# A change to a kernel

A Trainium2 kernel in raw Bass for eight cores. Each change is traced through the code before it is run; then its result is given, and at the end why.

## The inputs

From the reference program:

~~~python
kernel_name = 'mk_prb_d2_jaxref_r8_d1d3a8'
~~~

The reference program's inputs, by name, type and shape, before any split over the cores:

~~~text
L0_attn_x: float32 [4, 1024, 128]
L0_attn_WQ: float32 [128, 128]
L0_attn_WK: float32 [128, 128]
L0_attn_WO: float32 [128, 128]
L0_attn_Winv: float32 [128, 128]
L0_attn_U_b: float32 [128, 64]
L0_attn_V_b: float32 [128, 64]
L0_attn_W_b: float32 [128, 64]
L0_attn_bias_b: float32 [128]
L0_attn_U_t: float32 [128, 64]
L0_attn_V_t: float32 [128, 64]
L0_attn_W_t: float32 [128, 64]
L0_attn_X_t: float32 [128, 64]
L0_attn_bias_t: float32 [128]
L0_attn_alpha_bi: float32 []
L0_attn_alpha_tri: float32 []
L0_ffn_W1: float32 [8, 128, 512]
L0_ffn_b1: float32 [8, 512]
L0_ffn_W2: float32 [8, 256, 128]
L0_ffn_b2: float32 [8, 128]
L0_ffn_Wr: float32 [128, 8]
L0_ffn_br: float32 [8]
L1_attn_c_attn_w: float32 [128, 384]
L1_attn_c_attn_b: float32 [384]
L1_attn_c_proj_w: float32 [128, 128]
L1_attn_c_proj_b: float32 [128]
L1_ffn_w_freq_real: float32 [128, 128]
L1_ffn_w_freq_imag: float32 [128, 128]
L1_ffn_bias: float32 [128]
~~~

## The kernel

This version passes the check below. Parts that the changes do not touch are left out, as marked.

~~~python
from contextlib import ExitStack
import numpy as np
import concourse.bass as bass
from concourse import mybir
F32 = mybir.dt.float32
F32R = mybir.dt.float32r
ALU = mybir.AluOpType
ACT = mybir.ActivationFunctionType
AX = mybir.AxisListType
B, T, D, R = 4, 1024, 128, 64
E, HF = 8, 256
NH, HD = 16, 8
ST = 4
# ... lines 14 to 17 left out
HALVES = N_CORES // B
P = 128
OWN = T // HALVES
NO = OWN // P
NG = OWN // ST
NTL = NO + 1
# ... lines 24 to 31 stand in the diff
SCALE = float(np.float32(1) / np.sqrt(np.float32(HD)))
LN1 = (slice(0, 3), slice(3, NX))
KW = 2 * NG + P
HG = 4
# ... lines 36 to 38 left out
PARTS = ("local", "own", "other")
EARLY = dict(ident=P, Wr=E, br=E, desc=E, flag=1, nflag=1, otherm=1, low=2)
PACK0 = dict(Winv=D, WO=D, WQ=D, WK=D, vb=3 * R, wb=3 * R, ub=2 * R, ut=R, xt=R, bias_b=1, bias_t=1, al_bi=1,
             al_tri=1, al_rows=1, b1=2 * HF // P * E)
PACK1 = dict(wrep=2 * NH * 32, wv=D, wf=2 * D, dft=3 * D, cproj=D, bqk=2 * HG, bv=D)
def columns(pack):
    at, out = 0, {}
    for name, n in pack.items():
        out[name] = slice(at, at + n)
        at += n
    return out, at
class Chain:
    def __init__(self, eng, sem):
        self.eng, self.sem, self.n = eng, sem, 0
    def __call__(self, ins):
        self.n += 1
        ins.then_inc(self.sem, 1)
        self.eng.wait_ge(self.sem, self.n)
# ... lines 57 to 102 left out
DVE_PIECE = PIECE[0, 2]
# ... lines 104 to 117 left out
        self.before = dict.fromkeys("VKANMSPOTYUF", 0)
# ... lines 119 to 123 left out
        return sum(self.before[k] for k in MISC)
# ... lines 125 to 130 left out
def build(nc, a, out):
    with ExitStack() as ctx:
        def sb(name, shape, dt=F32):
            return ctx.enter_context(nc.sbuf_tensor(name, shape, dt))
        def sem(name):
            return ctx.enter_context(nc.semaphore(name))
        banks = ctx.enter_context(nc.psum_tensor("banks", [P, 8, 512], F32))
        bank = [banks[:, i, :] for i in range(8)]
        (early_at, early_n), (pack0_at, pack0_n), (pack1_at, pack1_n) = columns(EARLY), columns(PACK0), columns(PACK1)
        x = sb("x_tok", [P, NX, D])
        early, pack0, pack1 = sb("early", [P, early_n]), sb("pack0", [P, pack0_n]), sb("pack1", [P, pack1_n])
        experts = sb("experts", [P, E, 2 * HF + 2 * D])
        bias2, rcount = sb("bias2", [2, 2 * D]), sb("rcount", [P, TOK])
        e_ = {k: early[:, v] for k, v in early_at.items()}
        w = {k: pack0[:, v] for k, v in pack0_at.items()}
        w1 = {k: pack1[:, v] for k, v in pack1_at.items()}
        ident = e_["ident"]
        b1 = w["b1"].rearrange("p (k e) -> p k e", e=E)
        stats, ln = sb("stats", [P, NX, 6]), sb("ln", [P, 7, NX])
        moments = sb("moments", [P, NX, 2])
        power, warm = sb("power", [P, NX]), sb("warm", [P, 1])
        xst, gsum = sb("xst", [P, NX, D]), sb("gsum", [P, 3, D])
        ones = sb("ones", [P, 512])
        xnT, z, zs = sb("xnT", [P, TOK]), sb("z", [P, TOK]), sb("zs", [P, TOK])
        carry = sb("carry", [P, 2])
        xh, xl = sb("xh", [P, TOK], F32R), sb("xl", [P, TOK], F32R)
        W1s = sb("W1s", [P, 2 * E, 2 * HF], F32R)
        KE = GH * TOK // (2 * HF)
        W1h, W1l = ([W1s[:, (k * KE + e) if e < KE else 2 * KE + k * (E - KE) + e - KE, :] for e in range(E)]
                    for k in range(2))
        LQ, LK, UB, UTb = sb("LQ", [P, 3 * R]), sb("LK", [P, 4 * R]), sb("UB", [P, D]), sb("UTb", [R + E + 1, D])
        woT, bb = sb("woT", [P, D]), sb("bb", [P, 2])
        lg, gt, gs = sb("lg", [P, NTL, E]), sb("gt", [P, 3, NTL, E]), sb("gs", [P, 4, NTL])
        w9 = sb("w9", [P, NTL, E + 1])
        CW = max(hi - lo for lo, hi in CHUNKS) * P
        sa, sB, sc, tc = sb("sa", [P, CW]), sb("sB", [P, CW]), sb("sc", [R, CW]), sb("tc", [R, CW])
        triw = sb("triw", [R + E + 1, TOK])
        UT, b2a, tri, w9T = UTb[0:R, :], UTb[R:, :], triw[0:R, :], triw[R:, :]
        sil, actT = sb("sil", [P, 2, CW]), sb("actT", [P, 2, 2, CW])
        identr = sb("identr", [P, P], F32R)
        xn2, xn2T = sb("xn2", [P, NTL, D]), sb("xn2T", [P, TOK])
        xn2h, xn2l = sb("xn2h", [P, TOK], F32R), sb("xn2l", [P, TOK], F32R)
# ... lines 173 to 177 left out
        mstr, mloc = sb("mstr", [P, OWN]), sb("mloc", [P, P])
        mstr_r, mloc_r = sb("mstr_r", [P, OWN], F32R), sb("mloc_r", [P, P], F32R)
# ... lines 180 to 185 left out
        qs, ks, qm = sb("qs", [P, HG, OWN], F32R), sb("ks", [P, 2, TOK], F32R), sb("qm", [P, 2, PW], F32R)
        kz0 = sb("kz", [P, GH, TOK], F32R)
# ... lines 188 to 192 left out
        free = experts[:, :, :].rearrange("p e n -> p (e n)")
        pT = free[:, 0:8 * 512].rearrange("p (u q) -> p u q", u=8)
        onum = free[:, 8 * 512:9 * 512].rearrange("p (u q) -> p u q", u=2)
        on = free[:, 9 * 512:10 * 512].rearrange("p (t d) -> p t d", t=NO)
        oT = free[:, 10 * 512:11 * 512].rearrange("p (k q) -> p k q", k=PAIRS)
        xo_in, xh_ready, xn2h_ready = sem("xo_in"), sem("xh_ready"), sem("xn2h_ready")
        x_in, early_in, pack0_in, pack1_in = sem("x_in"), sem("early_in"), sem("pack0_in"), sem("pack1_in")
        small_in, rcount_in = sem("small_in"), sem("rcount_in")
        expert_in = [sem(f"expert_in{e}") for e in range(E)]
        g_chain, d_chain = sem("g_chain"), sem("d_chain")
        g_const, mask_ready, warm_ready = sem("g_const"), sem("mask_ready"), sem("warm_ready")
        var_ready, root_ready = sem("var_ready"), sem("root_ready")
        ln_ready, xn_ready, xno_ready, gsum_ready = sem("ln_ready"), sem("xn_ready"), sem("xno_ready"), sem("gsum_ready")
        xT_ps, gT_ps, xT_ready, xl_ready = sem("xT_ps"), sem("gT_ps"), sem("xT_ready"), sem("xl_ready")
        scan_ready, z_ready = sem("scan_ready"), sem("z_ready")
        set1_ps, set1_sb, set2_ps, set2_sb = sem("set1_ps"), sem("set1_sb"), sem("set2_ps"), sem("set2_sb")
        bb_ready, g_ps, g_sb = sem("bb_ready"), sem("g_ps"), sem("g_sb")
        lg_ps, dif_ready, tanh_ready, w9_ready = sem("lg_ps"), sem("dif_ready"), sem("tanh_ready"), sem("w9_ready")
        w9_ps, w9T_ready, lg_used = sem("w9_ps"), sem("w9T_ready"), sem("lg_used")
        r_ps, r_act, r_dve = sem("r_ps"), sem("r_act"), sem("r_dve")
        w1h_ready, w1l_ready, w1l1_ready = sem("w1h_ready"), sem("w1l_ready"), sem("w1l1_ready")
        h_ps, sil_ready, h_used = sem("h_ps"), sem("sil_ready"), sem("h_used")
        y_ps, y_used = sem("y_ps"), sem("y_used")
        xn2_ready, xn2_ps, xn2T_ready, xn2l_ready = sem("xn2_ready"), sem("xn2_ps"), sem("xn2T_ready"), sem("xn2l_ready")
        wreph_ready, wrepl_ready, identr_ready = sem("wreph_ready"), sem("wrepl_ready"), sem("identr_ready")
        m_ps, m_used = sem("m_ps"), {b: sem(f"m_used{b}") for b in FILLS_OF}
        hp_ready = sem("hp_ready")
        qk_ready, k_rows, kz_clear = sem("qk_ready"), [sem(f"k_rows{g}") for g in range(HG)], sem("kz_clear")
        k0_ready = sem("k0_ready")
        a_ps, a_used, n_hi, n_ready, qm_ready = sem("a_ps"), sem("a_used"), sem("n_hi"), sem("n_ready"), sem("qm_ready")
        v_ready, s_ps, p_ready, p_used = sem("v_ready"), sem("s_ps"), sem("p_ready"), sem("p_used")
        on_ready, rd_ready, on_done = sem("on_ready"), sem("rd_ready"), sem("on_done")
        oT_ready, f_ps, out_ready, out_done = sem("oT_ready"), sem("f_ps"), sem("out_ready"), sem("out_done")
        block = ctx.enter_context(nc.Block())
        cols = [slice(lo * P, hi * P) for lo, hi in CHUNKS]
        width = [(hi - lo) * P for lo, hi in CHUNKS]
        def sub(c, t):
            return slice((t - CHUNKS[c][0]) * P, (t - CHUNKS[c][0] + 1) * P)
# ... lines 231 to 237 left out
        def pair(p):
            return slice(p * PW, (p + 1) * PW)
        def misc_full(eng, wk):
            eng.wait_ge(m_ps, wk.fills() + 1)
# ... lines 242 to 252 stand in the diff
                        PIECE[g, m] for m, v in enumerate(PIECES[g]) if v[0] == "K")):
                    sp.wait_ge(*converted(wk.piece()))
                    if g >= KZ:
                        sp.wait_ge(s_ps, (g - KZ + 1) * PAIRS * SETS)
                    n = TOK if g else PIECES[0][1][2]
                    for r in range(GH):
                        rows = slice(32 * r, 32 * r + 32)
                        sp.dma_start(kz[g % KZ][rows, r, 0:n].bitcast(F32),
                                     ks[rows, g % 2, 0:n].bitcast(F32)).then_inc(k_rows[g], 16)
            wk = Walk()
            sp.wait_ge(kz_clear, 1)
            wk.run(layer1, EARLY_STEPS)
            sp.wait_ge(kz_clear, 2)
            wk.run(layer1, GAP_STEPS + STEPS)
            for i in range(2):
                sp.wait_ge(out_ready, i + 1)
                sp.dma_start(out[:, 2 * i:2 * i + 2, :], x[:, 2 * i:2 * i + 2, :]).then_inc(out_done, 16)
            sp.wait_ge(out_done, 2 * 16)
        @block.scalar
        def _(act):
            S = nc.scalar
# ... lines 274 to 280 stand in the diff
            def xn2T_out(c):
                act.wait_ge(xn2l_ready, c + 1)
                S.activation(xn2T[:, cols[c]], bank[X2B[c]][:, 0:width[c]], ACT.Copy).then_inc(xn2T_ready, 1)
            def high(e):
# ... lines 285 to 291 stand in the diff
                S.activation(xh[:, cols[c]], bank[6 + c][:, 0:width[c]], ACT.Copy).then_inc(xh_ready, 1)
            def layer1(wk, kind, g, i):
                if kind == "K":
                    misc_full(act, wk)
# ... lines 296 to 303 left out
                    elif side == "Q":
                        S.activation(kt[piece % SLOTS][:, 0:n], o, ACT.Identity, scale=SCALE, bias=bqs[:, g:g + 1])
                    else:
                        S.activation(kt[piece % SLOTS][:, 0:n], o, ACT.Identity, bias=w1["bqk"][:, HG + g:HG + g + 1])
                    k = "QK".index(side)
                    S.activation(hp[piece % SLOTS][:, 0:n], o, ACT.Identity, scale=(lowq[:, :], e_["low"][:, 1:2])[k],
                                 bias=bl[:, k, g:g + 1]).then_inc(hp_ready if piece == DVE_PIECE else m_used[wk.misc()], 1)
                elif kind == "V":
                    misc_full(act, wk)
                    at = 0
                    for lo, hi in V_SLOTS[i]:
                        n = (hi - lo) * D
                        last = S.activation(vaug[:, lo:hi, :, 0:HD], bank[wk.misc()][:, at:at + n]
                                            .rearrange("p (j h e) -> p j h e", h=NH, e=HD), ACT.Copy)
                        at += n
                    last.then_inc(m_used[wk.misc()], 1)
                elif kind == "S":
# ... lines 321 to 324 left out
                    S.activation(pT[:, n % 8, :], bank[score_bank(n)[0]], ACT.Exp,
                                 bias=e_["otherm"] if PARTS[i // 2] == "other" else 0.0).then_inc(p_ready, 1)
                elif kind == "O":
# ... lines 328 to 330 left out
                    S.activation(onum[:, g % 2, :], bank[OB][:, pair(g % PAIRS)], ACT.Copy).then_inc(on_ready, 1)
                elif kind == "T":
                    normalised[g] = (m_used[wk.misc()], wk.of_bank() + 1)
                elif kind == "U":
                    misc_full(act, wk)
                    S.activation(oT[:, g, :], bank[wk.misc()][:, 0:PW], ACT.Copy).then_inc(m_used[wk.misc()], 1)
            normalised, wk = {}, Walk()
            act.wait_ge(g_chain, 1)
# ... lines 339 to 353 stand in the diff
                    S.activation(xst[:, t, :], x[:, t, :], ACT.Identity, scale=ln[:, 5, t:t + 1],
                                 bias=ln[:, 6, t:t + 1]).then_inc(xno_ready, 1)
                act.wait_ge(early_in, 16)
                S.activation(identr[:, :], ident, ACT.Copy).then_inc(identr_ready, 1)
            def folded():
                act.wait_ge(set2_ps, 1)
                S.activation(LQ[:, :], bank[6][:, 0:3 * R], ACT.Copy)
                S.activation(LK[:, 0:3 * R], bank[6][:, 3 * R:6 * R], ACT.Copy)
                S.activation(LK[:, 3 * R:4 * R], w["xt"], ACT.Copy)
                S.activation(UB[:, :], bank[6][:, 6 * R:6 * R + D], ACT.Identity, scale=w["al_rows"])
                S.activation(UT, bank[7][0:R, 0:D], ACT.Identity, scale=w["al_tri"][0:R, :])
                S.activation(b2a[0:1, :], bank[7][0:1, D:2 * D], ACT.Copy).then_inc(set2_sb, 1)
            def half_difference():
                act.wait_ge(dif_ready, 1)
                S.activation(gs[:, 3, :], gs[:, 2, :], ACT.Tanh, scale=0.5).then_inc(tanh_ready, 1)
            def routing_out():
                act.wait_ge(small_in, 2 * 16)
                act.wait_ge(w9_ps, 1)
                S.activation(w9T[:, 0:512], bank[6][R:R + E + 1, :], ACT.Copy)
                S.activation(w9T[:, 512:TOK], bank[6][R + 32:R + 32 + E + 1, 0:P], ACT.Copy).then_inc(w9T_ready, 1)
            for c in range(2):
                n = width[c]
                for e in range(E):
                    for j in range(2):
                        u = c * 2 * E + 2 * e + j
                        act.wait_ge(h_ps, u + 1)
                        if u >= 2:
# ... lines 381 to 392 stand in the diff
                    if e == R_AT[c]:
                        act.wait_ge(r_ps, c * 5 + 1)
                        if c:
                            act.wait_ge(r_dve, 1)
                        S.activation(sa[:, 0:n], bank[6][:, 0:n], ACT.Copy).then_inc(r_act, 1)
                    if e == R_AT[c] + 1:
                        act.wait_ge(r_ps, c * 5 + 3)
# ... lines 400 to 408 stand in the diff
                        S.activation(wreph[:, :, :, :], wrep, ACT.Copy).then_inc(wreph_ready, 1)
                        act.wait_ge(mask_ready, 1)
                        S.activation(mstr_r[:, :], mstr[:, :], ACT.Copy)
                        S.activation(mloc_r[:, :], mloc[:, :], ACT.Copy).then_inc(identr_ready, 1)
                        S.activation(lowq[:, :], e_["low"][:, 0:1], ACT.Copy, scale=SCALE)
                        S.activation(bl[:, 1, :], w1["bqk"][:, HG:2 * HG], ACT.Identity, scale=e_["low"][:, 1:2])
                        S.activation(bqs[:, :], w1["bqk"][:, 0:HG], ACT.Copy, scale=SCALE).then_inc(identr_ready, 1)
                        act.wait_ge(identr_ready, 3)
                        S.activation(bl[:, 0, :], bqs[:, :], ACT.Identity, scale=e_["low"][:, 0:1]).then_inc(identr_ready, 1)
                    if c == 0 and e == 6:
                        act.wait_ge(g_ps, 1)
                        S.activation(aT[:, :, :], bank[7][:, 0:2 * D].rearrange("p (k n) -> p k n", k=2), ACT.Copy,
                                     scale=1.0 / D).then_inc(g_sb, 1)
                    if c == 1 and e == 0:
                        act.wait_ge(g_ps, 2)
                        S.activation(G[:, :], bank[7][:, 2 * D:3 * D], ACT.Copy).then_inc(g_sb, 1)
# ... lines 425 to 430 left out
            S.activation(ln[:, 4, 0:1], ones[:, 0:1], ACT.Exp)
# ... lines 432 to 436 left out
        def _(pool):
            G_ = nc.gpsimd
            link = Chain(pool, g_chain)
            link(G_.memset(power[:, :], -0.5))
            G_.memset(qm[:, :, :].bitcast(F32), 0.0).then_inc(warm_ready, 1)
            G_.memset(ones[:, :], 1.0)
# ... lines 443 to 445 left out
                pool.wait_ge(var_ready, turn)
                G_.tensor_tensor(ln[:, 2, t], ln[:, 1, t], power[:, t], ALU.pow).then_inc(root_ready, 1)
            def low(e):
                pool.wait_ge(w1h_ready, e + 1)
# ... lines 450 to 469 stand in the diff
                link(G_.memset(mloc[:, :], 0.0))
                G_.affine_select(out=mstr[:, :], in_=mstr[:, :], compare_op=ALU.is_ge, fill=MASK,
                                 base=-(ST - 1), pattern=[[1, OWN]], channel_multiplier=-ST)
                link(G_.affine_select(out=mloc[:, :], in_=mloc[:, :], compare_op=ALU.is_ge, fill=MASK,
# ... lines 474 to 476 left out
                link(last)
# ... lines 478 to 482 left out
            def masks_clear():
                link(G_.memset(mask1[:, :, :], 0.0))
            def masks_global():
                G_.affine_select(out=mask1[:, :, 0:NG], in_=mask1[:, :, 0:NG], compare_op=ALU.is_ge, fill=MASK,
                                 base=-(ST - 1), pattern=[[P, NO], [-ST, NG]], channel_multiplier=1)
                pool.wait_ge(early_in, 16)
                G_.tensor_tensor(mask1[:, :, NG:2 * NG], ones[:, 0:NO * NG].rearrange("p (t k) -> p t k", t=NO),
                                 e_["otherm"].unsqueeze(2).broadcast_to([P, NO, NG]), ALU.mult)
# ... lines 491 to 527 left out
        def _(dve):
            link = Chain(dve, d_chain)
            V = nc.vector
            def variance(t):
                for k in range(t.start, t.stop):
                    last = V.bn_aggr(moments[:, k, :], stats[:, k, :])
                link(last)
                V.tensor_scalar(ln[:, 1, t], moments[:, t, 1], EPS, None, ALU.add).then_inc(var_ready, 1)
            def inverse_sd(t, turn):
# ... lines 537 to 540 left out
                link(V.scalar_tensor_tensor(out=s0, in0=s0, scalar=-0.5, in1=var, op0=ALU.mult, op1=ALU.mult))
                link(V.scalar_tensor_tensor(out=rstd, in0=s0, scalar=1.5, in1=r, op0=ALU.add, op1=ALU.mult))
                if turn == 2:
                    link(V.scalar_tensor_tensor(out=nmr, in0=mean, scalar=-1.0, in1=rstd, op0=ALU.mult, op1=ALU.mult))
            def normalise(dst, t):
                return V.tensor_scalar(dst[:, t, :], x[:, t, :], moments[:, t, 0:1], ln[:, 5, t:t + 1],
                                       ALU.subtract, ALU.mult)
            def statistics(lo, hi):
                for t in range(lo, hi):
                    last = V.bn_stats(stats[:, t, :], x[:, t, :])
                return last
            def normalise1(c):
                inverse_sd(LN1[c], c + 1)
                dve.sem_inc(ln_ready, 1)
                for t in range(*CHUNKS[c]):
                    last = normalise(xst, t)
                last.then_inc(xn_ready, 1)
            def x_low(c):
                dve.wait_ge(xh_ready, c + 1)
                V.tensor_tensor(xl[:, cols[c]], bank[6 + c][:, 0:width[c]], xh[:, cols[c]].bitcast(F32),
                                ALU.subtract).then_inc(xl_ready, 1)
# ... lines 562 to 576 stand in the diff
                link(V.tensor_tensor(lg[:, :, :], bank[5][:, 3 * D:3 * D + NTL * E].rearrange("p (t e) -> p t e", t=NTL),
                                     e_["br"].unsqueeze(1).broadcast_to(wide), ALU.add))
                dve.sem_inc(lg_used, 1)
                top(lg[:, :, :], gt[:, 0, :, :], gs[:, 0, :], gs[:, 3, :])
            def second_best():
                link(V.scalar_tensor_tensor(out=gt[:, 1, :, :], in0=gt[:, 0, :, :], scalar=-3.0e38, in1=lg[:, :, :],
                                            op0=ALU.mult, op1=ALU.add))
                top(gt[:, 1, :, :], gt[:, 2, :, :], gs[:, 1, :], gs[:, 3, :])
                V.tensor_tensor(gs[:, 2, :], gs[:, 1, :], gs[:, 0, :], ALU.subtract).then_inc(dif_ready, 1)
            wide = [P, NTL, E]
            def top(logits, hot, best, tmp):
                link(V.tensor_reduce(best, logits, AX.X, ALU.max))
                link(V.tensor_tensor(hot, logits, best.unsqueeze(2).broadcast_to(wide), ALU.is_equal))
                link(V.tensor_tensor(hot, hot, e_["desc"].unsqueeze(1).broadcast_to(wide), ALU.mult))
                link(V.tensor_reduce(tmp, hot, AX.X, ALU.max))
                link(V.tensor_tensor(hot, hot, tmp.unsqueeze(2).broadcast_to(wide), ALU.is_equal))
# ... lines 593 to 602 stand in the diff
                V.scalar_tensor_tensor(out=z[:, OWN:TOK], in0=zs[:, OWN:TOK], scalar=carry[:, 1:2],
                                       in1=rcount[:, OWN:TOK], op0=ALU.add, op1=ALU.mult).then_inc(z_ready, 1)
            def routing():
                dve.wait_ge(tanh_ready, 1)
                V.tensor_scalar(gs[:, 0, :], gs[:, 3, :], -0.5, 0.5, ALU.mult, ALU.add)
                link(V.tensor_scalar(gs[:, 1, :], gs[:, 3, :], 0.5, 0.5, ALU.mult, ALU.add))
                V.tensor_tensor(gt[:, 0, :, :], gt[:, 0, :, :], gs[:, 0, :].unsqueeze(2).broadcast_to(wide), ALU.mult)
                link(V.tensor_tensor(gt[:, 2, :, :], gt[:, 2, :, :], gs[:, 1, :].unsqueeze(2).broadcast_to(wide), ALU.mult))
                V.tensor_tensor(w9[:, :, 1:E + 1], gt[:, 0, :, :], gt[:, 2, :, :], ALU.add).then_inc(w9_ready, 1)
            def statistics2(c, lo, hi):
                dve.wait_ge(y_used, c * E + E)
                return statistics(lo, hi)
            def normalise2(c):
                for t in range(*CHUNKS[c]):
                    last = normalise(xn2, t)
                last.then_inc(xn2_ready, 1)
            def tokens_low(c):
                dve.wait_ge(xn2h_ready, c + 1)
                V.tensor_tensor(xn2l[:, cols[c]], bank[X2B[c]][:, 0:width[c]], xn2h[:, cols[c]].bitcast(F32),
                                ALU.subtract).then_inc(xn2l_ready, 1)
            def weigh(c, e):
                k = c * E + e
                dve.wait_ge(w9_ready, 1)
                dve.wait_ge(y_ps, k + 1)
                if k:
                    dve.wait_ge(y_used, k)
                for t in range(*CHUNKS[c]):
                    last = V.scalar_tensor_tensor(out=x[:, t, :], in0=bank[4 + e % 2][:, sub(c, t)],
                                                  scalar=w9[:, t, e + 1:e + 2], in1=x[:, t, :],
                                                  op0=ALU.mult, op1=ALU.add)
                last.then_inc(y_used, 1)
            for c, (lo, hi) in enumerate(CHUNKS):
                n = width[c]
                for e in range(E):
                    for j in range(2):
                        u = c * 2 * E + 2 * e + j
                        dve.wait_ge(sil_ready, u + 1)
                        if u == 4:
                            dve.wait_ge(y_ps, 1)
                        V.scalar_tensor_tensor(out=actT[:, e % 2, j, 0:n], in0=bank[2 * (u % 2) + 1][:, 0:n],
                                               scalar=b1[:, 2 + j, e:e + 1], in1=sil[:, u % 2, 0:n],
# ... lines 644 to 657 stand in the diff
                        V.tensor_tensor(sB[:, 0:n], sa[:, 0:n], bank[7][:, 0:n], ALU.mult).then_inc(r_dve, 1)
                    if e == R_AT[c] + 1:
                        dve.wait_ge(r_ps, c * 5 + 4)
                        dve.wait_ge(r_act, c * 2 + 2)
                        V.tensor_tensor(tc[:, 0:n], sc[:, 0:n], bank[7][0:R, 0:n], ALU.mult).then_inc(r_dve, 1)
                        dve.wait_ge(r_dve, c * 4 + 2)
                        V.tensor_tensor(tri[:, cols[c]], tc[:, 0:n], bank[7][R:2 * R, 0:n], ALU.mult).then_inc(r_dve, 1)
                    if e == R_AT[c] + 2:
                        dve.wait_ge(r_ps, c * 5 + 5)
                        dve.wait_ge(y_used, c * E + e - 1)
                        V.tensor_tensor(x[:, lo:hi, :], x[:, lo:hi, :],
                                        bank[7][:, 0:n].rearrange("p (t d) -> p t d", d=D), ALU.add).then_inc(r_dve, 1)
                        dve.wait_ge(r_dve, c * 4 + 4)
                    if c * E + e >= 2:
                        weigh(*((c, e - 1) if e else (0, E - 1)))
                    if c and e == 0:
                        statistics2(0, 0, 1)
                    if c and e == 1:
                        link(statistics2(0, 1, CHUNKS[0][1]))
                    if c and e == LN2_AT - 3:
                        variance(slice(*CHUNKS[0]))
# ... lines 679 to 685 left out
            def layer1(wk, kind, g, i):
                if kind == "K" and wk.piece() == DVE_PIECE:
# ... lines 688 to 690 left out
                    for r in range(GH):
                        rows = slice(32 * r, 32 * r + 32)
                        V.scalar_tensor_tensor(out=kz[0][rows, r, lo:hi], in0=bank[wk.misc()][rows, 0:n],
                                                      scalar=w1["bqk"][rows, HG + g:HG + g + 1],
                                                      in1=hp[DVE_PIECE % SLOTS][rows, 0:n].bitcast(F32),
                                                      op0=ALU.add, op1=ALU.subtract).then_inc(k0_ready, 1)
                    dve.wait_ge(k0_ready, GH)
                    dve.sem_inc(m_used[wk.misc()], 1)
                elif kind == "Y":
                    lo, hi = CHUNKS[0] if i == 0 else (CHUNKS[1][0], NO)
                    misc_full(dve, wk)
                    V.tensor_tensor(x[:, lo:hi, :], x[:, lo:hi, :],
                                    bank[wk.misc()][:, 0:(hi - lo) * D].rearrange("p (t d) -> p t d", d=D),
                                    ALU.add).then_inc(m_used[wk.misc()], 1)
# ... lines 705 to 719 left out
                elif kind == "N":
# ... lines 721 to 723 left out
                    V.tensor_scalar(hi, top4, -1.0, None, ALU.mult).then_inc(n_hi, 1)
                    dve.wait_ge(n_hi, g + 1)
                    V.scalar_tensor_tensor(out=lo, in0=top4, scalar=-1.0, in1=hi.bitcast(F32),
                                           op0=ALU.mult, op1=ALU.subtract).then_inc(n_ready, 1)
                elif kind == "M":
# ... lines 729 to 731 left out
                    V.tensor_tensor(qm[:, g % 2, :], bank[wk.misc()][:, 0:PW],
                                    qs[:, g // PAIRS, pair(g % PAIRS)].bitcast(F32), ALU.add).then_inc(qm_ready, 1)
                    dve.wait_ge(qm_ready, g + 1)
                    dve.sem_inc(m_used[wk.misc()], 1)
                elif kind == "T":
# ... lines 737 to 742 left out
                    V.tensor_tensor(on[:, 2 * p:2 * p + 2, heads * GH * HD:(heads + 1) * GH * HD]
                                    .rearrange("p t (r e) -> p t r e", r=GH),
                                    sums[:, :, :, 0:HD], inv.broadcast_to([P, 2, GH, HD]),
                                    ALU.mult).then_inc(m_used[wk.misc()], 1)
                elif kind == "F":
# ... lines 748 to 751 left out
                    V.tensor_tensor(x[:, tiles, :], x[:, tiles, :],
                                    bank[AB[g][0]][:, 0:PW].rearrange("p (t d) -> p t d", d=D),
                                    ALU.add).then_inc(out_ready, 1)
            added, wk = [], Walk()
            wk.run(layer1, EARLY_STEPS)
            link(statistics2(1, *CHUNKS[1]))
            variance(slice(*CHUNKS[1]))
            wk.run(layer1, GAP_STEPS)
            inverse_sd(slice(*CHUNKS[1]), 4)
# ... lines 761 to 764 left out
        def _(pe):
            def mm(o, l, r_, first=True, last=True, **k):
                return pe.matmul(o, l, r_, start=first, stop=last, **k)
            cos, sin, nsin = (w1["dft"][:, k * D:(k + 1) * D] for k in range(3))
            real, imag = (w1["wf"][:, k * D:(k + 1) * D] for k in range(2))
            def transposes1(c):
                pe.wait_ge(xn_ready, c + 1)
                for t in range(*CHUNKS[c]):
                    last = pe.transpose(bank[6 + c][:, sub(c, t)], xst[:, t, :], ident)
                last.then_inc(xT_ps, 1)
            def warm_up(n):
# ... lines 776 to 788 stand in the diff
                    last = mm(bank[5][:, 3 * D + t * E:3 * D + (t + 1) * E], xnT[:, t * P:(t + 1) * P], e_["Wr"])
                last.then_inc(lg_ps, 1)
            def folded():
                pe.wait_ge(xl_ready, 2)
                pe.wait_ge(set1_sb, 1)
                pe.wait_ge(bb_ready, 2)
                mm(bank[6][:, 0:3 * R], w["WQ"], w["vb"])
                mm(bank[6][:, 3 * R:6 * R], w["WK"], w["wb"])
                mm(bank[6][:, 6 * R:6 * R + D], w["ub"], woT[:, :])
                mm(bank[7][0:R, 0:D], w["ut"], woT[:, :])
# ... lines 799 to 806 stand in the diff
                for j in range(2):
                    u = c * 2 * E + 2 * e + j
                    if u >= 2:
                        pe.wait_ge(h_used, u - 1)
# ... lines 811 to 818 stand in the diff
                pe.wait_ge(h_used, c * 2 * E + 2 * e + 2)
                if c * E + e >= 2:
                    pe.wait_ge(y_used, c * E + e - 1)
                for t in range(lo, hi):
                    for j in range(2):
                        last = mm(bank[4 + e % 2][:, sub(c, t)], actT[:, e % 2, j, sub(c, t)],
                                  experts[:, e, 2 * HF + j * D:2 * HF + (j + 1) * D], j == 0, j == 1)
                last.then_inc(y_ps, 1)
            def transposes2(c):
# ... lines 828 to 830 left out
                for t in range(*CHUNKS[c]):
                    last = pe.transpose(bank[X2B[c]][:, sub(c, t)], xn2[:, t, :], ident)
                last.then_inc(xn2_ps, 1)
            def layer1(wk, kind, g, i):
                heads, p = g // PAIRS, g % PAIRS
                tiles = [slice(k * P, (k + 1) * P) for k in range(NO)]
# ... lines 837 to 943 left out
                elif kind == "Y":
                    lo, hi = CHUNKS[0] if i == 0 else (CHUNKS[1][0], NO)
# ... lines 946 to 948 left out
                    for t in range(lo, hi):
                        mm(o[:, tiles[t - lo]], ones[0:2, 0:P], bias2[:, 0:D], t == lo, False, skip_group_check=True)
                        last = mm(o[:, tiles[t - lo]], xn2T[:, tiles[t]], G[:, :], False, True, skip_group_check=True)
                    last.then_inc(m_ps, 1)
                elif kind == "U":
                    pe.wait_ge(*normalised[UNITS - PAIRS + g])
                    for t in range(2):
                        last = pe.transpose(o[:, tiles[t]], on[:, 2 * g + t, :], ident)
# ... lines 957 to 960 left out
                    pe.wait_ge(a_used, 2 * GH * UNITS)
                    for t in range(2):
                        last = mm(bank[AB[g][0]][:, tiles[t]], oT[:, g, tiles[t]], w1["cproj"])
                    last.then_inc(f_ps, 1)
# ... lines 965 to 977 stand in the diff
                            pe.wait_ge(z_ready, 2)
                        else:
                            pe.wait_ge(r_dve, 4)
                            pe.wait_ge(g_sb, 2)
                        mm(bank[6][:, 0:n], LQ[:, 0:2 * R], xc).then_inc(r_ps, 1)
                        mm(bank[7][:, 0:n], LK[:, 0:2 * R], zc).then_inc(r_ps, 1)
                    if e == R_AT[c] + 1:
                        pe.wait_ge(r_act, c * 2 + 1)
                        mm(bank[6][0:R, 0:n], LQ[:, 2 * R:3 * R], xc).then_inc(r_ps, 1)
                        if c == 0:
                            pe.wait_ge(w9_ready, 1)
                            for t in range(NTL):
                                row, at = (R, t * P) if t < 4 else (R + 32, 0)
                                last = mm(bank[6][row:row + E + 1, at:at + P], w9[:, t, :], ident)
                            last.then_inc(w9_ps, 1)
                        pe.wait_ge(r_dve, c * 4 + 1)
                        mm(bank[7][:, 0:n], LK[:, 2 * R:4 * R], zc).then_inc(r_ps, 1)
                    if e == R_AT[c] + 2:
# ... lines 996 to 1001 left out
                            last = mm(bank[7][:, s], triw[:, t * P:(t + 1) * P], UTb[:, :], False, True)
                        last.then_inc(r_ps, 1)
                    if c == 1 and e == QK_AT:
                        pe.wait_ge(r_dve, 8)
# ... lines 1006 to 1020 stand in the diff
                        mm(bank[7][:, 0:D], real, cos, True, False)
                        mm(bank[7][:, 0:D], imag, sin, False, True)
                        mm(bank[7][:, D:2 * D], imag, cos, True, False)
# ... lines 1024 to 1035 left out
def constants(half):
    k = np.arange(P)
    low = np.zeros((P, 2))
    low[:, 0] = k % 32 // HD == 2
    low[:, 1] = k % 32 // HD == 1
# ... lines 1041 to 1043 left out
    made = dict(ident=np.eye(P), desc=np.tile(np.arange(E, 0, -1), (P, 1)), flag=np.full((P, 1), half),
                nflag=np.full((P, 1), 1 - half), otherm=np.full((P, 1), 0.0 if half else MASK), low=low,
                dft=np.concatenate([np.cos(angle), np.sin(angle), -np.sin(angle)], 1),
                rcount=np.tile(np.concatenate([own, other]), (P, 1)))
# ... lines 1048 to 1052 left out
def kernel(**inputs):
# ... lines 1054 to 1059 left out
    sp = {n[7:]: v for n, v in a.items() if n.startswith("L1_ffn_")}
# ... lines 1061 to 1066 left out
    pack0 = dict(Winv=l0["Winv"], WO=l0["WO"], WQ=l0["WQ"], WK=l0["WK"],
                 vb=np.concatenate([l0["V_b"], l0["V_b"], l0["V_t"]], 1),
                 wb=np.concatenate([l0["W_b"], l0["W_b"], l0["W_t"]], 1),
                 ub=np.concatenate([l0["U_b"], l0["U_b"]], 1), ut=l0["U_t"], xt=l0["X_t"],
                 bias_b=l0["bias_b"], bias_t=l0["bias_t"], al_bi=rows(l0["alpha_bi"]), al_tri=rows(l0["alpha_tri"]),
                 al_rows=np.concatenate([np.ones((R, 1), np.float32), rows(l0["alpha_bi"])[R:]]),
                 b1=ff["b1"].reshape(E, 2 * HF // P, P).transpose(2, 1, 0))
# ... lines 1074 to 1079 left out
    experts = np.concatenate([ff["W1"], ff["W2"].reshape(E, 2, P, D).transpose(0, 2, 1, 3).reshape(E, P, 2 * D)], 2)
    bias2 = np.stack([np.tile(l1["c_proj_b"], 2), np.tile(sp["bias"], 2)])
    maps = []
    for core in range(N_CORES):
        b, half = divmod(core, HALVES)
# ... lines 1085 to 1100 left out
    for core in range(N_CORES):
        b, half = divmod(core, HALVES)
        y[b, half * OWN:(half + 1) * OWN] = got.results[core]["out_dram"].transpose(1, 0, 2).reshape(OWN, D)
    return y
~~~

## The check

Each version is built for the chip and then run in the instruction-level simulator with its race detector on. The run must end, and the outputs must be finite and agree with the reference within bounds. A version can fail by a data race, a semaphore race, a deadlock, NaN or inf, wrong values, a read of memory that it has not written, or a refusal by the build. The simulator fills memory that was never written with NaN and refuses most reads of bytes that still belong to an earlier tile. The race detector takes semaphore waits and drains, with what follows from them, as order. Queue order serves between TensorE's matmuls and transposes, except in the row-tile case below; on another engine it does not order a compute instruction's write after an earlier compute instruction's read, whatever the distance. It also counts as data races, when nothing orders them, two engines on one PSUM bank and 32-partition quadrant, reads included; two matmuls from different row tiles of one tiling mode into one bank and quadrant; and two Pool instructions in which different Q7 cores both read or both write the same 16 partitions, the cores being counted from each operand's start partition. A wait on an engine's compute instruction covers its earlier compute instructions. Most reads of SBUF or PSUM bytes last written under another tensor's name are refused, padding included.

## Change 1, to the kernel above

~~~diff
--- before.py
+++ after.py
@@ -24,8 +24,8 @@
 TOK = NTL * P
 NX = NO + ST
 CHUNKS = ((0, 3), (3, 5))
-R_AT = (3, 2)
-WARM = 24
+R_AT = (4, 2)
+WARM = (23, 2)
 LN2_AT = 5
 QK_AT = E - 1
 X2B = (6, 3)
@@ -242,11 +242,13 @@
         @block.sync
         def _(sp):
             sp.dma_start(x[:, LN1[0], :], a["x"][:, LN1[0], :]).then_inc(x_in, 16)
-            sp.dma_start(experts[:, 0, :], a["experts"][0]).then_inc(expert_in[0], 16)
             sp.dma_start(x[:, LN1[1], :], a["x"][:, LN1[1], :]).then_inc(xo_in, 16)
-            sp.dma_start(pack0[:, :], a["pack0"]).then_inc(pack0_in, 16)
-            for e in range(1, E):
+            for e in range(E):
                 sp.dma_start(experts[:, e, :], a["experts"][e]).then_inc(expert_in[e], 16)
+                if e == 1:
+                    sp.dma_start(pack0[:, :], a["pack0"]).then_inc(pack0_in, 16)
+                if e == 3:
+                    sp.dma_start(rcount[:, :], a["rcount"]).then_inc(rcount_in, 16)
             sp.dma_start(pack1[:, :], a["pack1"]).then_inc(pack1_in, 16)
             def layer1(wk, kind, g, i):
                 if kind == "K" and wk.piece() == (PIECE[0, 1] if g == 0 else max(
@@ -274,7 +276,6 @@
             act.dma_start(early[:, :], a["early"]).then_inc(early_in, 16)
             act.dma_start(UTb[R + 1:, :], a["b2"]).then_inc(small_in, 16)
             act.dma_start(bias2[:, :], a["bias2"]).then_inc(small_in, 16)
-            act.dma_start(rcount[:, :], a["rcount"]).then_inc(rcount_in, 16)
             def xn2_out(c):
                 act.wait_ge(xn2_ps, c + 1)
                 S.activation(xn2h[:, cols[c]], bank[X2B[c]][:, 0:width[c]], ACT.Copy).then_inc(xn2h_ready, 1)
@@ -285,7 +286,7 @@
                 act.wait_ge(expert_in[e], 16)
                 S.activation(W1h[e], experts[:, e, 0:2 * HF], ACT.Copy).then_inc(w1h_ready, 1)
             def xT_out(c):
-                act.wait_ge(xl_ready, c + 1)
+                act.wait_ge(xT_ps, c + 1)
                 S.activation(xnT[:, cols[c]], bank[6 + c][:, 0:width[c]], ACT.Copy).then_inc(xT_ready, 1)
             def xh_out(c):
                 act.wait_ge(xT_ps, c + 1)
@@ -339,15 +340,17 @@
             S.activation(warm[:, :], power[:, 0:1], ACT.Silu)
             high(0)
             xh_out(0)
+            xT_out(0)
             high(1)
-            act.wait_ge(pack0_in, 16)
-            S.activation(bb[:, 0:1], w["bias_b"], ACT.Identity, scale=w["al_bi"], bias=w["bias_b"]).then_inc(bb_ready, 1)
-            act.wait_ge(set1_ps, 1)
-            S.activation(w["vb"][:, R:2 * R], bank[4][:, 0:R], ACT.Copy)
-            S.activation(w["wb"][:, R:2 * R], bank[4][:, R:2 * R], ACT.Copy)
-            S.activation(woT[:, :], bank[4][:, 2 * R:2 * R + D], ACT.Copy).then_inc(set1_sb, 1)
-            act.wait_ge(bb_ready, 1)
-            S.activation(bb[:, 1:2], w["bias_t"], ACT.Identity, scale=w["al_tri"], bias=bb[:, 0:1]).then_inc(bb_ready, 1)
+            def weights_out():
+                act.wait_ge(pack0_in, 16)
+                S.activation(bb[:, 0:1], w["bias_b"], ACT.Identity, scale=w["al_bi"], bias=w["bias_b"]).then_inc(bb_ready, 1)
+                act.wait_ge(set1_ps, 1)
+                S.activation(w["vb"][:, R:2 * R], bank[4][:, 0:R], ACT.Copy)
+                S.activation(w["wb"][:, R:2 * R], bank[4][:, R:2 * R], ACT.Copy)
+                S.activation(woT[:, :], bank[4][:, 2 * R:2 * R + D], ACT.Copy).then_inc(set1_sb, 1)
+                act.wait_ge(bb_ready, 1)
+                S.activation(bb[:, 1:2], w["bias_t"], ACT.Identity, scale=w["al_tri"], bias=bb[:, 0:1]).then_inc(bb_ready, 1)
             def others():
                 act.wait_ge(ln_ready, 2)
                 for t in range(NTL, NX):
@@ -381,12 +384,15 @@
                             act.wait_ge(h_used, u - 1)
                         S.activation(sil[:, u % 2, 0:n], bank[2 * (u % 2)][:, 0:n], ACT.Silu,
                                      bias=b1[:, j, e:e + 1]).then_inc(sil_ready, 1)
-                        if u == 0:
-                            xT_out(0)
                         if u == 1:
                             xh_out(1)
                             xT_out(1)
+                            high(2)
+                        if u == 2:
+                            weights_out()
                     if c == 0 and e == 1:
+                        others()
+                    if c == 0 and e == 2:
                         folded()
                     if c == 0 and e == 2:
                         half_difference()
@@ -400,9 +406,7 @@
                         S.activation(sc[:, 0:n], bank[6][0:R, 0:n], ACT.Copy).then_inc(r_act, 1)
                         if c == 0:
                             routing_out()
-                    if c == 0 and e == 0:
-                        others()
-                    if c == 0 and e + 2 < E:
+                    if c == 0 and 0 < e < E - 2:
                         high(e + 2)
                     if c == 0 and e == E - 1:
                         act.wait_ge(pack1_in, 16)
@@ -450,20 +454,20 @@
                 G_.tensor_tensor(W1l[e], experts[:, e, 0:2 * HF], W1h[e].bitcast(F32),
                                  ALU.subtract).then_inc(w1l_ready, 1)
             root(LN1[0], 1)
-            pool.wait_ge(xn_ready, 1)
             low(0)
             root(LN1[1], 2)
+            low(2)
             pool.wait_ge(xn_ready, 2)
             pool.wait_ge(xno_ready, ST - 1)
             G_.tensor_tensor(gsum[:, 0, :], xst[:, NO, :], xst[:, NO + 1, :], ALU.add)
             link(G_.tensor_tensor(gsum[:, 1, :], xst[:, NO + 2, :], xst[:, NO + 3, :], ALU.add))
             G_.tensor_tensor(gsum[:, 2, :], gsum[:, 0, :], gsum[:, 1, :], ALU.add).then_inc(gsum_ready, 1)
-            low(2)
             low(3)
+            low(4)
             pool.wait_ge(rcount_in, 16)
             pool.wait_ge(scan_ready, 1)
             G_.tensor_tensor(z[:, 0:OWN], zs[:, 0:OWN], rcount[:, 0:OWN], ALU.mult).then_inc(z_ready, 1)
-            for e in range(4, E):
+            for e in range(5, E):
                 low(e)
             def masks_transposed():
                 G_.memset(mstr[:, :], 0.0)
@@ -562,15 +566,15 @@
             dve.wait_ge(x_in, 16)
             link(statistics(*CHUNKS[0]))
             variance(LN1[0])
+            dve.wait_ge(xo_in, 16)
+            statistics(CHUNKS[0][1], NX - 1)
             normalise1(0)
-            dve.wait_ge(xo_in, 16)
-            statistics(CHUNKS[1][0], NX - 2)
+            link(statistics(NX - 1, NX))
+            variance(LN1[1])
             x_low(0)
-            link(statistics(NX - 2, NX))
-            variance(LN1[1])
+            normalise1(1)
             dve.wait_ge(w1h_ready, 2)
             V.tensor_tensor(W1l[1], experts[:, 1, 0:2 * HF], W1h[1].bitcast(F32), ALU.subtract).then_inc(w1l1_ready, 1)
-            normalise1(1)
             def best_one():
                 dve.wait_ge(lg_ps, 2)
                 dve.wait_ge(early_in, 16)
@@ -593,10 +597,11 @@
             def running_sums():
                 dve.wait_ge(gT_ps, 1)
                 dve.wait_ge(g_const, 1)
-                link(V.tensor_tensor_scan(zs[:, OWN:TOK], ones[:, 0:NG], bank[5][:, 0:P], 0.0, ALU.mult, ALU.add))
+                link(V.tensor_tensor_scan(zs[:, OWN:TOK], ones[:, 0:NG], bank[7][:, 3 * D:4 * D], 0.0, ALU.mult, ALU.add))
                 link(V.tensor_tensor(carry[:, 0:1], zs[:, TOK - 1:TOK], e_["flag"], ALU.mult))
                 V.tensor_tensor_scan(zs[:, 0:OWN], ones[:, 0:OWN], xnT[:, 0:OWN], carry[:, 0:1],
                                      ALU.mult, ALU.add).then_inc(scan_ready, 1)
+            def others_mean():
                 dve.wait_ge(scan_ready, 1)
                 link(V.tensor_tensor(carry[:, 1:2], zs[:, OWN - 1:OWN], e_["nflag"], ALU.mult))
                 dve.wait_ge(rcount_in, 16)
@@ -644,14 +649,16 @@
                                                op0=ALU.add, op1=ALU.mult).then_inc(h_used, 1)
                         if u == 1:
                             x_low(1)
-                        if u == 1:
+                        if u == 3:
                             best_one()
-                        if u == 3:
+                            second_best()
+                        if u == 5:
+                            routing()
+                            weigh(0, 0)
+                        if u == 7:
                             running_sums()
-                            second_best()
-                    if c == 0 and e == 2:
-                        routing()
-                        weigh(0, 0)
+                        if u == 8:
+                            others_mean()
                     if e == R_AT[c]:
                         dve.wait_ge(r_ps, c * 5 + 2)
                         dve.wait_ge(r_act, c * 2 + 1)
@@ -776,13 +783,15 @@
                 for _ in range(n):
                     mm(bank[3], qm[:, 0, 0:P], qm[:, :, :])
             pe.wait_ge(warm_ready, 1)
-            warm_up(WARM)
+            warm_up(WARM[0])
             pe.wait_ge(early_in, 16)
             transposes1(0)
-            pe.wait_ge(pack0_in, 16)
-            mm(bank[4][:, 0:R], w["Winv"], w["wb"][:, 0:R])
-            mm(bank[4][:, R:2 * R], w["Winv"], w["vb"][:, 0:R])
-            pe.transpose(bank[4][:, 2 * R:2 * R + D], w["WO"], ident).then_inc(set1_ps, 1)
+            warm_up(WARM[1])
+            def inverses():
+                pe.wait_ge(pack0_in, 16)
+                mm(bank[4][:, 0:R], w["Winv"], w["wb"][:, 0:R])
+                mm(bank[4][:, R:2 * R], w["Winv"], w["vb"][:, 0:R])
+                pe.transpose(bank[4][:, 2 * R:2 * R + D], w["WO"], ident).then_inc(set1_ps, 1)
             def logits(c):
                 pe.wait_ge(xT_ready, c + 1)
                 for t in range(*CHUNKS[c]):
@@ -799,8 +808,8 @@
                 mm(bank[7][0:1, D:2 * D], bb[:, 1:2], woT[:, :]).then_inc(set2_ps, 1)
             def others_sum():
                 pe.wait_ge(gsum_ready, 1)
-                pe.wait_ge(lg_used, 1)
-                pe.transpose(bank[5][:, 0:P], gsum[:, 2, :], ident).then_inc(gT_ps, 1)
+                pe.wait_ge(set2_sb, 1)
+                pe.transpose(bank[7][:, 3 * D:4 * D], gsum[:, 2, :], ident).then_inc(gT_ps, 1)
             def hidden(c, e):
                 n = width[c]
                 pe.wait_ge(*((w1l1_ready, 1) if e == 1 else (w1l_ready, e + 1 - (e > 1))))
@@ -811,8 +820,11 @@
                     for half in range(2):
                         o, hcols = bank[2 * (u % 2) + half][:, 0:n], slice(half * HF + j * P, half * HF + (j + 1) * P)
                         mm(o, W1h[e][:, hcols], xh[:, cols[c]], True, False)
-                        mm(o, W1h[e][:, hcols], xl[:, cols[c]], False, False)
-                        last = mm(o, W1l[e][:, hcols], xh[:, cols[c]], False, True)
+                        mm(o, W1l[e][:, hcols], xh[:, cols[c]], False, False)
+                    pe.wait_ge(xl_ready, c + 1)
+                    for half in range(2):
+                        o, hcols = bank[2 * (u % 2) + half][:, 0:n], slice(half * HF + j * P, half * HF + (j + 1) * P)
+                        last = mm(o, W1h[e][:, hcols], xl[:, cols[c]], False, True)
                     last.then_inc(h_ps, 1)
             def down(c, e):
                 lo, hi = CHUNKS[c]
@@ -965,13 +977,15 @@
             values, normalised, turned, wk = [], {}, {}, Walk()
             for c, (lo, hi) in enumerate(CHUNKS):
                 n, xc, zc = width[c], xnT[:, cols[c]], z[:, cols[c]]
-                pe.wait_ge(xl_ready, c + 1)
+                pe.wait_ge(xh_ready, c + 1)
                 for e in range(E):
                     hidden(c, e)
-                    if c == 0 and e < 2:
-                        logits(e)
                     if c == 0 and e == 0:
                         transposes1(1)
+                        inverses()
+                    if c == 0 and e == 1:
+                        logits(0)
+                        logits(1)
                     if e == R_AT[c]:
                         if c == 0:
                             pe.wait_ge(set2_sb, 1)
@@ -1006,15 +1020,15 @@
                         pe.wait_ge(xn2T_ready, 1)
                         pe.wait_ge(wrepl_ready, 1)
                         wk.run(layer1, EARLY_STEPS)
-                    if c == 0 and e == 2:
-                        pe.wait_ge(scan_ready, 1)
                     if c == 0 and e == 1:
                         pe.wait_ge(set1_sb, 1)
+                    if c == 0 and e == 2:
+                        folded()
+                        pe.wait_ge(lg_used, 1)
+                    if c == 0 and e == 3:
+                        others_sum()
                     if e or c:
                         down(*((c, e - 1) if e else (0, E - 1)))
-                    if c == 0 and e == 1:
-                        others_sum()
-                        folded()
                     if c == 0 and e == 6:
                         pe.wait_ge(pack1_in, 16)
                         pe.wait_ge(r_dve, 4)
~~~

### Trace

1. The diff, hunk by hunk:
   - Constants: `R_AT` (3,2) to (4,2); `WARM` becomes the pair (23,2).
   - SP: x's second part moves ahead of the experts; pack0 goes after expert 1 and rcount after expert 3, moved here from the ACT queue.
   - `xT_out`: the wait on `xl_ready` becomes `xT_ps`; it touches bank 6+c and xnT.
   - ACT prologue: `xT_out(0)` follows `xh_out(0)`; the set1 code becomes `weights_out`, run at u==2. `high(2)` moves to u==1, `others` to e==1, `folded` to e==2, and the later `high` calls run at e=1..5.
   - Pool: one `xn_ready` wait goes; the `low` calls are reordered.
   - DVE prologue: statistics are regrouped, and `normalise1(1)` comes before the W1l[1] subtraction.
   - `running_sums`: reads bank 7 columns 384:512 instead of bank 5; `others_mean` is split off.
   - DVE loop: best_one/second_best at u==3, routing/weigh at u==5, running_sums at u==7, others_mean at u==8.
   - PE: `inverses` after `hidden(0,0)`, and `others_sum` into bank 7. `hidden` defers its xl product; logits, folded and others_sum change place, and the waits change with them.

2. SP loads. Each transfer keeps its own semaphore: `pack0_in`, `rcount_in` and `expert_in[e]` all still reach 16. ACT's `weights_out` and PE's `inverses` wait for pack0; Pool and `others_mean` wait for rcount. `small_in` still receives two increments of 16, from b2 and bias2, so its wait for 32 remains right. No load is left without its wait.

3. `high` counts. Prologue 0 and 1, u==1 gives 2, and e=1..5 give 3..7: eight in order. Pool runs low 0, 2, 3, 4, 5, 6, 7, with expert 1 on DVE. `hidden` waits `w1l_ready, e + 1 - (e > 1)`: e=0 wants 1, e=2 wants 2, e=7 wants 7. The order agrees with the counts.

4. Could the early part deadlock? PE runs hidden(0,0), transposes1(1), inverses, then hidden(0,1), whose u=2 needs `h_used` 1 and u=3 needs 2. DVE gives both after sil 1 and 2. ACT at u==1 waits for `xT_ps` 2, already supplied by transposes1(1), and at u==2 for `set1_ps`, supplied by inverses. Logits wait `xT_ready` 1 and 2, both given before ACT's u=2. best_one at u==3 waits `lg_ps` 2, which PE issues before any wait that needs best_one. DVE's u==4 wait for `y_ps` 1 is met by down(0,0) in PE's e==1 trip. This stretch does not cycle.

5. Middle trips. PE's e==2 runs folded (`xl_ready` 2 from x_low(1) at DVE u==1; `bb_ready` 2 from weights_out), then waits `lg_used`, given in best_one. ACT's half_difference at e==2 waits `dif_ready`, given at DVE u==3; DVE's routing at u==5 gets `tanh_ready` from it. PE's others_sum at e==3 needs gsum, from Pool after ACT's others at e==1, and `set2_sb` from ACT at e==2. DVE's u==7 wait for `gT_ps` is then met. At e==4 PE wants `z_ready` 2: Pool gives one after `scan_ready`, DVE the other at u==8, whose hidden PE has already issued. These waits resolve too.

6. `hidden` reordering. Per bank: start True with W1h·xh, then W1l·xh, then after `xl_ready` the closing W1h·xl. The two halves use different banks, so one start flag does not clear the other's bits. TensorE matmuls complete in program order, so the sums stay right.

7. Bank 7 for the others' mean. others_sum waits `set2_sb`, so ACT has finished its folded reads of bank 7. The scan's DVE read follows `gT_ps`. The next printed PE writes to bank 7 follow `z_ready` 2, hence the scan. That new placement is ordered.

8. The DVE prologue: `link(statistics(NX - 1, NX))` waits on the last bn_stats, which covers the earlier ones before `variance(LN1[1])`. `normalise1(1)` keeps its own ordering through `inverse_sd`; the lines left out there are unchanged.

9. Bank 6 under `xT_out(0)`. ACT now runs `xh_out(0)`:
   `S.activation(xh[:, cols[c]], bank[6 + c]...).then_inc(xh_ready, 1)`, and right after it `xT_out(0)`, which waits `xT_ps` 1 (already met) and reads `bank[6 + c][:, 0:width[c]]`: bank 6, 384 columns, all 128 partitions. DVE's `x_low(0)` does `dve.wait_ge(xh_ready, c + 1)` and reads the same `bank[6 + c][:, 0:width[c]]` as an input of the subtraction.
   Does anything order these two reads? `xh_ready` 1 comes from the activation before xT_out(0), so it says nothing of xT_out's completion. DVE does not wait on `xT_ready` before x_low(0); its preceding waits are `x_in`, `xo_in`, its own chain and inverse_sd's, and the `ln_ready`/`xn_ready` it raises come before. In the other direction, xT_out(0) no longer waits `xl_ready`, the very wait that put it behind x_low(0). ACT waits on nothing of DVE's between the two. So both reads hang off the same event and are unordered.

10. Does read against read matter? The Trainium skill's PSUM page states that ScalarE and VectorE on one bank and quadrant at once raise PSUM_COLLISION, reads against reads included, with colliding reads mostly returning wrong data. The check counts that pair as a data race. All four quadrants of bank 6 are shared here.

11. The same for c=1: at u==1 ACT issues `xh_out(1)` then `xT_out(1)` on bank 7 (256 columns), while DVE's x_low(1) follows `xh_ready` 2 alone. The pair repeats, again with no order.

12. Weighing: semaphore counts, traced waits and accumulation hold. The unordered ACT and DVE reads of bank 6 exist on every schedule, since no semaphore path joins them, and they come in the first microseconds, before any output. The forecast is a data race from a PSUM bank conflict, met first at xT_out(0) against x_low(0).

Verdict before the run: it fails with a data race (chance of passing: 4 in 100).

### Result

The version failed with a data race.

~~~text
PsumBankConflict: PSUM bank conflict (core 0): DVE READ(banks) and the earlier Activation READ(banks) both use PSUM bank 6, partitions 0-31, and nothing orders them: the earlier instruction is Activation instruction #7 and engine DVE is only synchronized with Activation instructions through #6.
Prior Instruction I-105 : ACT Activation wait:S[xT_ps]>=1 out=[dt.float32@xnT_set:[[640, 128], [1, 384]]] in=[dt.float32@banks_set+3072:[[4096, 128], [1, 384]], 0, 1, 0] func=ActivationFunctionType.Copy  update:S[xT_ready]++1
Current Instruction I-656 : DVE TensorTensor wait:S[xh_ready]>=1 out=[dt.float32r@xl_set:[[640, 128], [1, 384]]] in=[dt.float32@banks_set+3072:[[4096, 128], [1, 384]], dt.float32@xh_set:[[640, 128], [1, 384]]] op=AluOpType.subtract  update:S[xl_ready]++1
~~~

## Trying a fix

Step 9 names the fault: Activation #7, `xT_out(0)`, and DVE's `x_low(0)` both read bank 6, synchronized only through #6. Step 11's pair matches. `x_low` must await `xT_ready`. Also, `weights_out` moved the `pack0_in` wait behind the first two Silus, which read `b1` in `pack0`.

~~~diff
--- before.py
+++ after.py
@@ -343,6 +343,6 @@
             xT_out(0)
             high(1)
+            act.wait_ge(pack0_in, 16)
             def weights_out():
-                act.wait_ge(pack0_in, 16)
                 S.activation(bb[:, 0:1], w["bias_b"], ACT.Identity, scale=w["al_bi"], bias=w["bias_b"]).then_inc(bb_ready, 1)
                 act.wait_ge(set1_ps, 1)
@@ -561,5 +561,5 @@
                 last.then_inc(xn_ready, 1)
             def x_low(c):
-                dve.wait_ge(xh_ready, c + 1)
+                dve.wait_ge(xT_ready, c + 1)
                 V.tensor_tensor(xl[:, cols[c]], bank[6 + c][:, 0:width[c]], xh[:, cols[c]].bitcast(F32),
                                 ALU.subtract).then_inc(xl_ready, 1)
~~~

`xT_ready` c + 1 covers both ACT reads and the write of `xh`, for banks 6 and 7. ACT reaches `xT_out` without waiting on that `x_low`, so no cycle forms. The hoisted `pack0_in` wait depends only on a load and, through `sil_ready`, also covers DVE's reads of `b1`. Counts stay as they were. The main risk is a further ordering fault in the rearranged middle trips or in left-out lines, which the early stop hid. Chance of passing: 85 in 100.

The patched version passed the check.

The pass confirms that both fixes together satisfy the check; it was not run on a chip. The patch cures the bank fault. It puts DVE's read behind both ACT reads, keeps `xT_out` free of `xl_ready` as the change wanted, and holds the first Silu for all of `pack0`. "`x_low` must await `xT_ready`" is too strong: `xT_out` could await `xl_ready`. "the first two Silus": three precede `weights_out`; the third is ordered through `inverses`. No run tested the hoist alone.

## Why change 1 failed

The rule comes from the check and from the Trainium skill's PSUM page: two engines on one bank and quadrant at once collide, reads included, and colliding readers mostly get wrong data. A chip whose two streams overlap is therefore harmed. Before the change, `act.wait_ge(xl_ready, c + 1)` in `xT_out` put ACT's second read behind DVE's read for both chunks.

The loads need the same care: a read must follow the completion of the DMA that writes it. The old prologue waited for `pack0_in` before the loop over the chunks, and `sil_ready` carried that order to DVE's reads of `b1`.

The trace in hindsight. The forecast was right, by the true cause: step 9 found the pair, step 10 the rule, and step 11 its twin on bank 7.

Step 2 is false: "No load is left without its wait." ACT's `bias=b1[:, j, e:e + 1]` and DVE's `scalar=b1[:, 2 + j, e:e + 1]` read pack0 from u=0, yet ACT reaches `pack0_in` only in `weights_out`, after the Silu at u==2, and PE's `inverses` follows hidden(0,0). Nothing holds the first two units for pack0. From u=2 on, `h_ps` stands behind `inverses` and its wait. This second race is read from the code: no message reports it, and the patched version removes it together with the first. Step 12 repeats the error where it says that "traced waits" hold.

Step 8 rested partly on left-out lines of `inverse_sd`. The failing run did not settle the deadlock tracing of steps 4 and 5. The patched version ran to the end with that order of trips, which fits them.

To carry over. When a change loosens or moves a wait on a PSUM copy-out or a load, list every reader that stood behind it: two engines reading the same 32-partition quadrant of one bank need an order, and an early reader may have leaned on a wait that now comes later.
